# A change to a kernel

A Trainium2 kernel in raw Bass. Each change is traced through the code before it is run; then its result is given, and at the end why.

## The inputs

The reference program's inputs, by name, type and shape:

~~~text
x: float32 [8, 100, 256]
ctx_512: float32 [8, 361, 128]
L0_attn_Wk: float32 [256, 256]
L0_attn_bk: float32 [256]
L0_attn_Wv: float32 [256, 1024]
L0_attn_bv: float32 [1024]
L0_attn_Wf: float32 [1024, 256]
L0_attn_bf: float32 [256]
L0_xattn_Wq: float32 [256, 256]
L0_xattn_bq: float32 [256]
L0_xattn_Wk: float32 [128, 256]
L0_xattn_bk: float32 [256]
L0_xattn_Wv: float32 [128, 256]
L0_xattn_bv: float32 [256]
L0_ffn_W_shared: float32 [256, 256]
L0_ffn_b_shared: float32 [256]
L0_ffn_W_experts: float32 [8, 256, 256]
L0_ffn_b_experts: float32 [8, 256]
L0_ffn_W_router: float32 [8, 256]
L0_ffn_b_router: float32 [8]
L1_attn_w_qkv: float32 [768, 256]
L1_attn_w_proj: float32 [256, 256]
L1_attn_b_proj: float32 [256]
L1_xattn_Wq: float32 [256, 256]
L1_xattn_bq: float32 [256]
L1_xattn_Wk: float32 [128, 256]
L1_xattn_bk: float32 [256]
L1_xattn_Wv: float32 [128, 256]
L1_xattn_bv: float32 [256]
L1_xattn_Wo: float32 [256, 256]
L1_xattn_bo: float32 [256]
L1_ffn_centroids: float32 [8, 256]
L1_ffn_routing_bias: float32 [8]
L1_ffn_Wfc_r: float32 [8, 1024, 256]
L1_ffn_Wproj_r: float32 [8, 256, 1024]
L1_ffn_Wfc_sh: float32 [2, 1024, 256]
L1_ffn_Wproj_sh: float32 [2, 256, 1024]
L2_attn_w_qkv: float32 [256, 768]
L2_attn_b_qkv: float32 [768]
L2_attn_w_proj: float32 [256, 256]
L2_attn_b_proj: float32 [256]
L2_xattn_Wq: float32 [256, 1024]
L2_xattn_Wk: float32 [128, 1024]
L2_xattn_Wv: float32 [128, 1024]
L2_xattn_Wo: float32 [1024, 256]
L2_xattn_bo: float32 [256]
L2_ffn_w1_w: float32 [1024, 256]
L2_ffn_w1_s: float32 [1024]
L2_ffn_w2_w: float32 [1024, 256]
L2_ffn_w2_s: float32 [1024]
L2_ffn_h1_w: float32 [1024, 1024]
L2_ffn_h1_s: float32 [1024]
L2_ffn_h2_w: float32 [1024, 1024]
L2_ffn_h2_s: float32 [1024]
L2_ffn_w3_w: float32 [256, 1024]
L2_ffn_w3_s: float32 [256]
L3_attn_Wq: float32 [256, 256]
L3_attn_Wk: float32 [256, 64]
L3_attn_Wv: float32 [256, 64]
L3_attn_Wo: float32 [256, 256]
L3_xattn_Wq: float32 [256, 256]
L3_xattn_Wkv: float32 [512, 128]
L3_xattn_Wo: float32 [256, 256]
L3_ffn_gru_w_ih: float32 [3072, 256]
L3_ffn_gru_w_hh: float32 [3072, 1024]
L3_ffn_expr_w: float32 [1024, 256]
L3_ffn_ctx_w: float32 [1024, 256]
L3_ffn_ctx_b: float32 [1024]
L3_ffn_gate_w: float32 [8, 512, 256]
L3_ffn_up_w: float32 [8, 512, 256]
L3_ffn_down_w: float32 [8, 256, 512]
L3_ffn_shared_gate_w: float32 [512, 256]
L3_ffn_shared_up_w: float32 [512, 256]
L3_ffn_shared_down_w: float32 [256, 512]
~~~

## The kernel

This version passes the check below. Parts that the changes do not touch are left out, as marked.

~~~python
from contextlib import ExitStack, contextmanager
import numpy as np
import concourse.bass as bass
from concourse import mybir
F32 = mybir.dt.float32
I32 = mybir.dt.int32
ACT = mybir.ActivationFunctionType
ALU = mybir.AluOpType
AX = mybir.AxisListType.X
B, S, D, E = 8, 100, 256, 8
T = B * S
P = 128
C = D // P
NK, KR, KC = 361, 121, 3
NKP = KR * KC
CTX = 128
H = 16
HD = D // H
F1, E1 = 1024, 10
F2 = 1024
F3, E3 = 512, 9
G, ED = 1024, 128
HALF = T // 2
EPS = 1e-5
MASKED = -1e30
def packing(*items):
    at, where = 0, {}
    for name, n in items:
        where[name] = (at, n)
        at += n
    return where, at
CONST, CONST_N = packing(("ident", P), ("rank", E), ("causal", S), ("window", S), ("cos", S), ("sin", S), ("m1_even", 1), ("m1_odd", 1), ("m4_even", 1), ("m4_odd", 1), ("ones", P),
                          ("ones8", 32))
WA, WA_N = packing(
# ... lines 35 to 40 left out
WB, WB_N = packing(
# ... lines 42 to 44 left out
WC, WC_N = packing(
    ("wq", C * 512), ("wqs", C * 512), ("wk", C * 512), ("wks", C * 512), ("wv", C * 512), ("wo", 4 * D),
    ("x_wq", C * 512), ("x_wk", 512), ("x_wv", 512), ("x_wo", 4 * D))
AT_WA = 0
AT_WB = 0
AT_WC = WB_N
AT_WORK = 21500
AT_FW = 34300
AT_WORK2 = 38396
ARENA = 42750
assert WA_N <= AT_WORK and WB_N + WC_N <= AT_WORK
LAP_A = dict(d_evac=20, a_evac=44, s_exp=12, xn=6, gate_d=2, gate_e=1, turn=1, p_ready=10, gelu=1, o_ready=1)
LAP_B = dict(d_evac=14, a_evac=32, s_exp=10, xn=2, p_ready=10)
LAP_C = dict(d_evac=10, a_evac=30, s_exp=10, xn=2, p_ready=10, rotated=2)
# ... lines 59 to 61 left out
    per.update(d_full=per["d_evac"], a_full=per["a_evac"])
    if "s_exp" in per:
        per.update(s_full=per["s_exp"], s_max=per["s_exp"])
class Count:
    def __init__(self, eng, sems):
        self.eng, self.sems = eng, sems
        self.before, self.now = dict(d_evac=2, a_evac=2, s_exp=2), {}
        self.lap, self.per, self.parity = None, {}, {"d": 0, "a": 0, "s": 0}
    def add(self, key, n=1):
        self.now[key] = self.now.get(key, 0) + n
        return self.now[key]
    def got(self, key):
        return self.now.get(key, 0)
    def value(self, key, n):
        value = self.before.get(key, 0) + n
        assert value > 0, (key, value)
        if self.lap is not None and self.per.get(key, 0):
            return self.lap * self.per[key] + value
        return value
    def wait(self, key, n):
        self.eng.wait_ge(self.sems[key], self.value(key, n))
    def next(self, key, n=1):
        self.wait(key, self.add(key, n))
    @contextmanager
    def laps(self, laps, per):
        for key, n in self.now.items():
            self.before[key] = self.before.get(key, 0) + n
        self.now, self.per = {}, per
        with self.eng.Fori(0, laps) as lap:
            self.lap = lap
            yield lap
        wrong = {key: n for key, n in self.now.items() if per.get(key) != n}
        assert not wrong, (wrong, self.now)
        for key, n in per.items():
            self.before[key] = self.before.get(key, 0) + laps * n
        self.now, self.lap, self.per = {}, None, {}
def build(nc, dram, out):
    with ExitStack() as ctx:
        def sb(name, shape):
            return ctx.enter_context(nc.sbuf_tensor(name, shape, F32))
        def scratch(name, shape):
            return nc.dram_tensor(name, shape, F32, kind="Internal").ap()
        X = sb("X", [S, B * D])
        XN = sb("XN", [S, B * D])
        XNT = sb("XNT", [P, C, T])
# ... lines 107 to 122 left out
        banks = ctx.enter_context(nc.psum_tensor("banks", [P, 8, 512], F32))
        turned = scratch("turned", (B, D * S))
        history = scratch("history", (B, S, G))
        def cut(pack, base, name, *dims):
            at, n = pack[name]
            a = arena[:, base + at:base + at + n]
            if len(dims) == 1:
                a = a.rearrange("p (k n) -> p k n", k=dims[0])
            return a
        def cst(name):
            at, n = CONST[name]
            return const[:, at:at + n]
        ident, ones, ones8 = cst("ident"), cst("ones"), cst("ones8")[0:1, :]
        at = AT_WORK
        def work(n):
            nonlocal at
            a = arena[:, at:at + n]
            at += n
            return a
# ... lines 142 to 171 left out
        whh = arena[:, 0:24576].rearrange("p (k j n) -> p k j n", k=8, j=4)
        wih = arena[:, 24576:30720].rearrange("p (k j n) -> p k j n", k=2, j=4)
        g0 = 30720
        def gru(n):
            nonlocal g0
            a = arena[:, g0:g0 + n]
            g0 += n
            return a
        h = gru(512).rearrange("p (i n) -> p i n", i=2)
        hT = gru(256).rearrange("p (c q) -> p c q", c=2)
        xt = gru(128).rearrange("p (i k q) -> p i k q", i=2, k=2)
        rz = gru(512)
        omz = gru(256)
        zh = gru(256)
        cand = gru(256)
        t1 = gru(256)
# ... lines 188 to 192 left out
        R = arena[0:S, 2048:2048 + 2 * G].rearrange("p (i g) -> p i g", i=2)
# ... lines 194 to 201 left out
        names = (
            "d_full", "d_evac", "a_full", "a_evac", "s_full", "s_max", "s_exp",
            "xn", "p_ready", "gelu", "o_ready", "rotated", "root_in", "root_out", "gate_d", "gate_e", "turn", "v_step", "a_step", "silu", "xt_zero", "phase", "raw",
            "rz_full", "n_full", "x_used", "x_slice", "rz_done", "n_in", "n_done", "h_new", "h_turned", "h_back",
            "pen_in", "R_used", "zeroed",
            "l_const", "l_x", "l_ctx", "l_wa", "l_wb", "l_wc", "l_fc", "l_pj", "l_rb", "l_w2", "l_s0", "l_s1",
            "l_s2", "l_s3", "l_w3", "l_gru", "l_cw", "l_h0", "l_h1", "l_gu", "l_dn", "l_ew", "l_R0", "l_R1",
            "o_turn", "l_out")
        sem = {name: ctx.enter_context(nc.semaphore(name)) for name in names}
        block = ctx.enter_context(nc.Block())
        RING = {"d": 4, "a": 6}
        MARK = {}
        def narrow(hh):
            return (hh, [(64 * (hh % 4 // 2), 64, hh // 4 + 4 * (hh % 2), hh // 4)])
        SELF = [[[narrow(4 * c + j) for c in range(4)] for j in (2 * u, 2 * u + 1)] for u in range(2)]
        CROSS = [[[narrow(hh)] for hh in (2 * u, 2 * u + 1)] for u in range(8)]
        WIDE = [[[(hh, [(64 * (hh % 2), 64, hh // 2, hh // 2)])] for hh in (2 * u, 2 * u + 1)] for u in range(8)]
        WHOLE = [[[(0, [(0, P, 0, 0), (0, P, 1, 1)])]]]
        def outputs_of(units, g, hh, w):
            if w == 32:
                return 32 * (hh % 4), hh // 4, g == 0, g == len(units) - 1
            if units is SELF:
                return 64 * (hh % 2), hh // 4, True, True
            return 64 * (hh % 2), hh // 2 % 4, g % 4 == 0, g % 4 == 3
        def probs_of(unit_slot, bank, keys):
            return (probs_s if keys == S else probs_x)[:, unit_slot, bank]
        def wa(name, *k):
            return cut(WA, AT_WA, name, *k)
        def wb(name, *k):
            return cut(WB, AT_WB, name, *k)
        def wc(name, *k):
            return cut(WC, AT_WC, name, *k)
        def like(dst, src):
            return src if len(dst.shape) == 2 else src.rearrange("p (a b) -> p a b", a=dst.shape[1])
        def per_column(bias, n, width):
            return bias[:, 0:n].unsqueeze(2).to_broadcast([P, n, width])
        @block.tensor
        def _(pe):
            n = Count(pe, sem)
            def open_unit(ring):
                n.wait(ring + "_evac", n.got(ring + "_evac") - 1)
                bank = RING[ring] + n.parity[ring]
                n.parity[ring] ^= 1
                return banks[:, bank, :], n.add(ring + "_evac")
            def evacuated(ring, unit=None):
                n.wait(ring + "_evac", n.got(ring + "_evac") if unit is None else unit)
            def full(ring, last):
                last.then_inc(sem[ring + "_full"], 1)
            def turn_rows(ring, src, chunks):
                u, k = open_unit(ring)
                for c in range(chunks):
                    last = nc.tensor.transpose(u[:, c * S:(c + 1) * S], src[:, c * P:(c + 1) * P], ident[0:S, 0:S])
                full(ring, last)
                return k
            def features(ring, w, lo, hi):
                u, k = open_unit(ring)
                for i, c in enumerate(range(lo, hi)):
                    for kk in range(C):
                        last = nc.tensor.matmul(u[:, i * S:(i + 1) * S], w[:, kk, c * P:(c + 1) * P], xnT[:, kk, :],
                                                start=kk == 0, stop=kk == C - 1)
                full(ring, last)
                return k
            def tokens(ring, parts, cols, bias=None):
                u, k = open_unit(ring)
                for i, (a, b) in enumerate(parts):
                    last = nc.tensor.matmul(u[0:S, 0:cols], a, b, start=i == 0, stop=bias is None and i == len(parts) - 1)
                if bias is not None:
                    last = nc.tensor.matmul(u[0:S, 0:cols], ones[0:1, 0:S], bias, start=False, stop=True)
                full(ring, last)
                return k
            def project(ring, w, lo, cols, bias=None):
                return tokens(ring, [(xnT[:, kk, :], w[:, kk, lo:lo + cols]) for kk in range(C)], cols, bias)
            def context_keys(w, chunks, rings):
                for c in range(chunks):
                    ring = rings[c % len(rings)]
                    u, _ = open_unit(ring)
                    full(ring, nc.tensor.matmul(u[:, 0:NK], w[:, c * P:(c + 1) * P], ctx_now[:, 0:NK], start=True, stop=True))
# ... lines 279 to 292 left out
            def scores(unit, keys):
                n.wait("s_exp", n.got("s_exp") - 1)
                slot = n.parity["s"]
                n.parity["s"] ^= 1
                for m in range(len(unit[0])):
                    for i, bank in enumerate(unit):
                        parts = bank[m][1]
                        for q, (r, w, cq, ck) in enumerate(parts):
                            last = nc.tensor.matmul(banks[0:S, 2 * slot + i, m * keys:(m + 1) * keys], qT[r:r + w, cq, :],
                                                    kT[r:r + w, ck, 0:keys], start=q == 0, stop=q == len(parts) - 1)
                last.then_inc(sem["s_full"], 1)
                return slot, n.add("s_exp")
# ... lines 305 to 338 left out
            def attention_whole():
                evacuated("a")
                evacuated("d")
                slot, done = scores(WHOLE[0], NK)
                n.wait("s_exp", done)
                u, k = open_unit("a")
                for c in range(KC):
                    last = nc.tensor.transpose(u[0:KR, c * S:(c + 1) * S], probs_x[:, slot, 0, c * KR:(c + 1) * KR], ident[0:S, 0:S])
                full("a", last)
                evacuated("a", k)
                tokens("d", [(pT[0:KR, 0, c, :], v[0:KR, c, 0:D]) for c in range(KC)], D)
                evacuated("d")
            def out_rows(chunks, w, bias):
                tokens("d", [(oT[:, c, :], w[:, c, :]) for c in range(chunks)], D, bias)
            def stay_warm(bank, count):
                for _ in range(count):
                    nc.tensor.matmul(bank[:, 0:P], ident, ident, start=True, stop=True, skip_group_check=True)
            def free_bank(ring):
                n.wait(ring + "_evac", n.got(ring + "_evac") - 1)
                return banks[:, RING[ring] + n.parity[ring], :]
            def normed(idle_products=14):
                stay_warm(free_bank("a"), idle_products)
                n.next("xn")
                evacuated("a", turn_rows("a", xn, C))
            pe.wait_ge(sem["l_const"], 16)
            pe.wait_ge(sem["l_wa"], 16)
            with n.laps(B, LAP_A) as lap:
                normed()
# ... lines 367 to 374 left out
                features("d", wa("x_wq", C), 0, 2)
                pe.wait_ge(sem["l_ctx"], 16 * lap + 16)
                context_keys(wa("x_wk"), C, "a")
                context_values(wa("x_wv"), D, wa("r_x_bv"), "a")
# ... lines 379 to 404 left out
                stay_warm(free_bank("a"), 18)
                pe.wait_ge(sem["turn"], 16 * lap + 16)
                turn_rows("a", o, C)
                evacuated("a")
# ... lines 409 to 415 left out
            def turn_all():
                n.next("xn")
                for b in range(B):
                    turn_rows("a", XN[:, b * D:], C)
                evacuated("a")
            def all_features(ring, parts, half):
                u, k = open_unit(ring)
                for i, (w, x) in enumerate(parts):
                    last = nc.tensor.matmul(u[:, 0:HALF], w, x[:, half * HALF:(half + 1) * HALF],
                                            start=i == 0, stop=i == len(parts) - 1)
                full(ring, last)
                return k
            def down(hid, w, chunks):
                for b in range(B):
                    tokens("d", [(hid[:, f, b * S:(b + 1) * S], w[:, f, :]) for f in range(chunks)], D)
            def router_rows(w):
                u, _ = open_unit("d")
                for b in range(B):
                    for kk in range(C):
                        last = nc.tensor.matmul(u[0:S, b * E:(b + 1) * E], XNT[:, kk, b * S:(b + 1) * S], w[:, kk, :],
                                                start=kk == 0, stop=kk == C - 1)
                full("d", last)
            turn_all()
            pe.wait_ge(sem["l_rb"], 32)
            router_rows(cent[:, :].rearrange("p (k e) -> p k e", k=C))
            MARK["F1"] = {key: n.value(key, n.got(key)) for key in ("d_evac", "a_evac")}
            with n.laps(E1, LAP_F1) as e:
                pe.wait_ge(sem["l_fc"], 16 * e + 16)
                for f in range(8):
                    for half in range(2):
                        all_features("a", [(fc[:, kk, f * P:(f + 1) * P], XNT[:, kk, :]) for kk in range(C)], half)
                evacuated("a")
                pe.wait_ge(sem["l_pj"], 16 * e + 16)
                down(h0T, pj, 8)
            pe.wait_ge(sem["l_wb"], 16)
            pe.wait_ge(sem["l_wc"], 16)
            with n.laps(B, LAP_B) as lap:
                normed()
# ... lines 454 to 460 left out
                features("d", wb("x_wq", C), 4, 8)
                pe.wait_ge(sem["l_ctx"], 16 * lap + 16 * (B + 1))
                context_keys(wb("x_wk"), 8, "da")
                context_values(wb("x_wv"), 1024, None, "adaada")
                attention(WIDE, NK, 64)
                out_rows(8, wb("x_wo", 8), wb("r_x_bo")[0:1, :])
            turn_all()
            pe.wait_ge(sem["l_w2"], 48)
            for f in range(8):
                for half in range(2):
# ... lines 471 to 474 left out
            for i in range(16):
                source = h0T if i < 8 else h1T
                if i == 8:
                    evacuated("a")
                pe.wait_ge(sem["l_s%d" % (i % 4)], 16 * (i // 4 + 1))
                for half in range(2):
                    k = all_features("a", [(slots[i % 4][:, kk, :], source[:, kk, :]) for kk in range(8)], half)
                MARK["slots"].append(n.value("a_evac", k))
            evacuated("a")
            pe.wait_ge(sem["l_w3"], 32)
            down(h0T, w3, 8)
            with n.laps(B, LAP_C) as lap:
# ... lines 487 to 495 left out
                features("a", wc("x_wq", C), 0, 4)
                pe.wait_ge(sem["l_ctx"], 16 * lap + 16 * (2 * B + 1))
                context_keys(wc("x_wk"), 4, "da")
                context_values(wc("x_wv"), 512, None, "a")
                attention(CROSS, NK, 32)
                out_rows(4, wc("x_wo", 4), None)
            turn_all()
            pe.wait_ge(sem["l_cw"], 32)
            pe.wait_ge(sem["zeroed"], 1)
            u, k = open_unit("d")
            for j in range(4):
                for kk in range(C):
                    nc.tensor.matmul(u[32 * j:32 * j + 32, 0:256], mean[:, kk, :], cw[:, kk, 256 * j:256 * j + 256],
                                     start=kk == 0, stop=False, skip_group_check=True)
                last = nc.tensor.matmul(u[32 * j:32 * j + 32, 0:256], ones8, cb[0:1, 256 * j:256 * j + 256],
                                        start=False, stop=True, skip_group_check=True)
            full("d", last)
            def turn_state(i):
                pt = banks[:, 4, :]
                for c in range(2):
                    last = nc.tensor.transpose(pt[:, c * P:(c + 1) * P], h[:, i, c * P:(c + 1) * P], ident[:, :])
                last.then_inc(sem["h_back"], 1)
            def x_part(i):
                for kk in range(C):
                    for j in range(4):
                        nc.tensor.matmul(banks[32 * j:32 * j + 32, i, :], xt[:, i, kk, :], wih[:, kk, j, 0:512],
                                         start=kk == 0, stop=False, skip_group_check=True)
                for kk in range(C):
                    for j in range(4):
                        last = nc.tensor.matmul(banks[32 * j:32 * j + 32, 2 + i, 256:512], xt[:, i, kk, :], wih[:, kk, j, 512:768],
                                                start=kk == 0, stop=False, skip_group_check=True)
                last.then_inc(sem["x_used"], 1)
            pe.wait_ge(sem["l_gru"], 32)
            pe.wait_ge(sem["x_slice"], 1)
            x_part(0)
            pe.wait_ge(sem["h_new"], 1)
            turn_state(1)
            with pe.Fori(0, S // 2) as t:
                for i in range(2):
                    pe.wait_ge(sem["h_turned"], 2 * t + i + 1)
                    for kk in range(8):
                        for j in range(4):
                            last = nc.tensor.matmul(banks[32 * j:32 * j + 32, i, :], hT[:, kk % 2, 32 * (kk // 2):32 * (kk // 2) + 32],
                                                    whh[:, kk, j, 0:512], start=False, stop=kk == 7, skip_group_check=True)
                    last.then_inc(sem["rz_full"], 1)
                    for kk in range(8):
                        for j in range(4):
                            last = nc.tensor.matmul(banks[32 * j:32 * j + 32, 2 + i, 0:256], hT[:, kk % 2, 32 * (kk // 2):32 * (kk // 2) + 32],
                                                    whh[:, kk, j, 512:768], start=False, stop=kk == 7, skip_group_check=True)
                    last.then_inc(sem["n_full"], 1)
                    pe.wait_ge(sem["x_slice"], 2 * t + i + 2)
                    x_part(1 - i)
                    stay_warm(banks[:, 5, :], 8)
                    pe.wait_ge(sem["h_new"], 2 * t + i + 2)
                    turn_state(i)
            pe.wait_ge(sem["l_ew"], 16)
            pe.wait_ge(sem["h_turned"], S + 1)
            for b in range(B):
                for j in range(2):
                    tokens("a", [(XNT[:, kk, b * S:(b + 1) * S], ew[:, kk, 512 * j:512 * j + 512]) for kk in range(C)], 512)
            pe.wait_ge(sem["pen_in"], 1)
            u, k = open_unit("d")
            full("d", nc.tensor.matmul(u[0:S, 0:1], ones[0:S, 0:S], pen[:, 8:9], start=True, stop=True))
            MARK["F3"] = {key: n.value(key, n.got(key)) for key in ("d_evac", "a_evac")}
            with n.laps(E3, LAP_F3) as e:
                pe.wait_ge(sem["l_gu"], 16 * e + 16)
                for f in range(4):
                    for half in range(2):
                        all_features("a", [(gu3[:, 0, kk, f * P:(f + 1) * P], XNT[:, kk, :]) for kk in range(C)], half)
                        all_features("d", [(gu3[:, 1, kk, f * P:(f + 1) * P], XNT[:, kk, :]) for kk in range(C)], half)
                evacuated("d")
                pe.wait_ge(sem["l_dn"], 16 * e + 16)
                down(h3, dn3, 4)
        @block.scalar
        def _(act):
            n = Count(act, sem)
            def take():
                n.next("a_full")
                bank = RING["a"] + n.parity["a"]
                n.parity["a"] ^= 1
                n.add("a_evac")
                return banks[:, bank, :]
            def evac(dst, rows, cols, func=ACT.Copy, scale=1.0):
                nc.scalar.activation(dst, like(dst, take()[0:rows, 0:cols]), func, scale=scale).then_inc(sem["a_evac"], 1)
            def queries(src, even, odd):
                nc.scalar.activation(flat(qT, 0, 4), src[:, 0:4 * S], ACT.Copy, scale=cst(even))
                return nc.scalar.activation(flat(qT, 4, 8), src[:, 0:4 * S], ACT.Copy, scale=cst(odd))
            def flat(t, lo, hi):
                return t[:, lo:hi, :].rearrange("p k s -> p (k s)")
# ... lines 585 to 597 left out
            def attention(units, keys):
                size = sum(len(bank) for bank in units[0])
                for g, unit in enumerate(units[:2]):
                    exps(unit, keys, size * g)
                for g, unit in enumerate(units):
                    for i in range(len(unit)):
                        if keys == S:
                            evac(pT[0:S, i, 0:4, :], S, 4 * S)
                        else:
                            evac(pT[0:KR, i, 0:KC, :], KR, KC * S)
                    if g + 2 < len(units):
                        exps(units[g + 2], keys, size * (g + 2))
            def values(width, rings="a"):
                cols = min(width, 512)
                pieces = [(c, j) for c in range(KC) for j in range(0, width, cols)]
                per = 512 // cols
                for i in range(0, len(pieces), per):
                    if rings[i // per % len(rings)] == "a":
                        c, j = pieces[i]
                        m = len(pieces[i:i + per])
                        evac(v[0:KR, c:c + m, j:j + cols], KR, m * cols)
            act.wait_ge(sem["l_wa"], 16)
            with n.laps(B, LAP_A) as lap:
                evac(flat(xnT, 0, 2), P, 2 * S)
# ... lines 622 to 654 left out
            def turned_all():
                for b in range(B):
                    evac(XNT[:, :, b * S:(b + 1) * S], P, 2 * S)
            turned_all()
            act.wait_ge(sem["raw"], 1)
            nc.scalar.activation(small[:, 0:2], small[:, 14:16], ACT.Sigmoid).then_inc(sem["raw"], 1)
            n.wait("gate_d", n.add("gate_d"))
# ... lines 662 to 678 left out
            turned_all()
            act.wait_ge(sem["l_w2"], 48)
            for f in range(8):
                for half in range(2):
# ... lines 683 to 698 left out
                attention(SELF, S)
                evac(flat(xnT, 0, 2), P, 2 * S)
                queries(take(), "m4_even", "m4_odd").then_inc(sem["a_evac"], 1)
                for c in (1, 3):
                    evac(kT[:, c, :], P, NK)
                values(512)
                attention(CROSS, NK)
            turned_all()
            n.add("d_evac")
            with act.Fori(0, S // 2) as t:
                for i in range(2):
                    act.wait_ge(sem["rz_full"], 2 * t + i + 1)
                    act.wait_ge(sem["h_new"], 2 * t + i + 1)
                    nc.scalar.activation(rz[:, :], banks[:, i, :], ACT.Sigmoid).then_inc(sem["rz_done"], 1)
                    act.wait_ge(sem["n_in"], 2 * t + i + 1)
                    nc.scalar.activation(cand[:, :], t1[:, :], ACT.Tanh).then_inc(sem["n_done"], 1)
            for b in range(B):
                if b:
                    act.wait_ge(sem["R_used"], b)
                for j in range(2):
                    evac(ex[:, 512 * j:512 * j + 512], S, 512)
            for i, norms in enumerate((dots[:, 0:2], small[:, 7])):
                act.wait_ge(sem["root_in"], i + 1)
                nc.scalar.activation(norms, norms, ACT.Sqrt).then_inc(sem["root_out"], 1)
            n.wait("gate_d", n.add("gate_d"))
            nc.scalar.activation(small[:, 12, :, 0], small[:, 11, :, 0], ACT.Exp).then_inc(sem["gate_e"], 1)
            n.add("gate_e")
            n.add("d_evac")
# ... lines 727 to 732 left out
        def _(dve):
            n = Count(dve, sem)
            steps = [0]
            def step(ins):
                steps[0] += 1
                ins.then_inc(sem["v_step"], 1)
                dve.wait_ge(sem["v_step"], steps[0])
            def settle():
                step(nc.vector.memset(idle[:, 0:1], 0.0))
            signals = [1]
            def signal(key, by=1):
                signals[0] += 1
                nc.vector.memset(idle[:, signals[0]:signals[0] + 1], 0.0).then_inc(sem[key], by)
            @contextmanager
            def laps(count, per):
                dve.sem_clear(sem["v_step"])
                steps[0] = 0
                with n.laps(count, per) as lap:
                    yield lap
                    settle()
                    dve.sem_clear(sem["v_step"])
                    steps[0] = 0
            def take():
                n.next("d_full")
                bank = RING["d"] + n.parity["d"]
                n.parity["d"] ^= 1
                n.add("d_evac")
                return banks[:, bank, :]
            def emptied(last):
                last.then_inc(sem["d_evac"], 1)
            def own():
                n.wait("d_evac", n.got("d_evac"))
            def kernel_rows(u, chunks, width=S):
                return u[:, 0:chunks * width].rearrange("p (k s) -> p k s", k=chunks)
            def evac(dst, rows, cols):
                emptied(nc.vector.tensor_copy(dst, like(dst, take()[0:rows, 0:cols])))
            def biased(dst, chunks, bias, scale=1.0):
                u = take()
                emptied(nc.vector.scalar_tensor_tensor(dst, kernel_rows(u, chunks), scale, per_column(bias, chunks, S),
                                                       ALU.mult, ALU.add))
            def inverse_root(y, x, t):
                step(nc.vector.tensor_scalar(x, x, EPS, None, ALU.add))
                step(nc.vector.tensor_scalar(y.bitcast(I32), x.bitcast(I32), 1, None, ALU.arith_shift_right))
                step(nc.vector.tensor_scalar(y.bitcast(I32), y.bitcast(I32), -1.0, float(0x5F3759DF), ALU.mult, ALU.add))
                for _ in range(3):
                    if x.shape[1] == 1:
                        step(nc.vector.scalar_tensor_tensor(t, y, x, y, ALU.mult, ALU.mult))
                    else:
                        step(nc.vector.tensor_tensor(t, y, y, ALU.mult))
                        step(nc.vector.tensor_tensor(t, t, x, ALU.mult))
                    step(nc.vector.tensor_scalar(t, t, -0.5, 1.5, ALU.mult, ALU.add))
                    step(nc.vector.tensor_tensor(y, y, t, ALU.mult))
            def queries(bias, at):
                u = kernel_rows(take(), 4)
                for odd in range(2):
                    last = nc.vector.scalar_tensor_tensor(qT[:, 4 * odd:4 * odd + 4, :], u, cst("m4_odd" if odd else "m4_even"),
                                                          per_column(bias[:, at + 4 * odd:], 4, S), ALU.mult, ALU.add)
                emptied(last)
            def norm():
                step(nc.vector.bn_stats(stats[:, 0, 0:6], xb))
                step(nc.vector.bn_aggr(stats[:, 0, 6:8], stats[:, 0, 0:6]))
                inverse_root(rstd[:, 0:1], stats[:, 0, 7:8], rstd[:, 1:2])
                nc.vector.tensor_scalar(xn, xb, stats[:, 0, 6:7], rstd[:, 0:1], ALU.subtract, ALU.mult
                                        ).then_inc(sem["xn"], 1)
                n.add("xn")
# ... lines 798 to 841 left out
            def add_unit():
                u = take()
                emptied(nc.vector.tensor_tensor(xb, xb, u[0:S, 0:D], ALU.add))
                own()
# ... lines 846 to 872 left out
            nc.vector.memset(small[:, :, :, :], 0.0).then_inc(sem["a_evac"], 2)
            dve.wait_ge(sem["l_x"], 16)
            dve.wait_ge(sem["l_wa"], 16)
            dve.wait_ge(sem["l_const"], 16)
            for odd, mask in enumerate(("m4_even", "m4_odd")):
                step(nc.vector.tensor_scalar(bq4[:, 4 * odd:4 * odd + 4], wa("y_bq"), cst(mask), None, ALU.mult))
# ... lines 879 to 901 left out
                def ready(last):
                    last.then_inc(sem["gate_d"], 1)
                    n.next("gate_d")
# ... lines 905 to 947 left out
            def phase_over():
                signal("phase")
            phase_over()
            norm_all()
            step(nc.vector.tensor_tensor(X[:, :], X[:, :], XN[:, :], ALU.add))
            dve.wait_ge(sem["l_rb"], 32)
            u = take()
            raw = u[0:S, 0:B * E].rearrange("p (b e) -> p b e", b=B)
# ... lines 956 to 958 left out
            nc.vector.memset(gates[:, E:E1, :], 1.0).then_inc(sem["raw"], 1)
            dve.wait_ge(sem["raw"], 2)
            top_two(B, small[:, 0], small[:, 1], gates[:, 0:E, :].rearrange("p e b -> p b e"), step)
            def experts(lap_gate):
                step(nc.vector.tensor_copy(gate_now[:, :].unsqueeze(1), gates[:, bass.ds(lap_gate, 1), :]))
            def weighted():
                for b in range(B):
                    xs = X[:, b * D:(b + 1) * D]
                    emptied(nc.vector.scalar_tensor_tensor(xs, take()[0:S, 0:D], gate_now[:, b:b + 1], xs, ALU.mult, ALU.add))
# ... lines 968 to 971 left out
            phase_over()
            dve.wait_ge(sem["l_wb"], 16)
            for odd, mask in enumerate(("m4_even", "m4_odd")):
                step(nc.vector.tensor_scalar(bq4[:, 8 + 4 * odd:12 + 4 * odd], wb("bq"), cst(mask), None, ALU.mult))
# ... lines 976 to 993 left out
            norm_all()
            dve.wait_ge(sem["l_w2"], 48)
            for f in range(8):
                for half in range(2):
# ... lines 998 to 1000 left out
            n.add("a_evac", 32)
            dve.wait_ge(sem["l_w3"], 32)
            for b in range(B):
                xs = X[:, b * D:(b + 1) * D]
# ... lines 1005 to 1032 left out
                settle()
                step(nc.vector.tensor_copy(X[:, bass.ds(lap * D, D)], xb))
            phase_over()
            norm_all()
            step(nc.vector.memset(mean[:, :, :], 0.0))
            n.wait("a_evac", n.got("a_evac"))
            for kk in range(C):
                last = nc.vector.tensor_reduce(mean[:, kk, 0:B], XNT[:, kk, :].rearrange("p (b s) -> p b s", b=B), AX, ALU.add)
            step(last)
            nc.vector.tensor_scalar(mean[:, :, :], mean[:, :, :], 1.0 / S, None, ALU.mult).then_inc(sem["zeroed"], 1)
            emptied(nc.vector.tensor_copy(h[:, 1, :], take()[:, 0:256]))
            own()
            signal("h_new")
            for i in range(2):
                signal("l_h%d" % i, 64)
            dve.wait_ge(sem["h_back"], 1)
            nc.vector.tensor_copy(hT[:, :, :].rearrange("p c q -> p (c q)"), banks[:, 4, 0:256]).then_inc(sem["h_turned"], 1)
            dve.sem_clear(sem["v_step"])
            steps[0] = 0
            with dve.Fori(0, S // 2) as t:
                for i in range(2):
                    dve.wait_ge(sem["rz_done"], 2 * t + i + 1)
                    step(nc.vector.tensor_tensor(zh[:, :], rz[:, 256:512], h[:, 1 - i, :], ALU.mult))
                    step(nc.vector.tensor_scalar(omz[:, :], rz[:, 256:512], -1.0, 1.0, ALU.mult, ALU.add))
                    dve.wait_ge(sem["n_full"], 2 * t + i + 1)
                    step(nc.vector.tensor_tensor(t1[:, :], rz[:, 0:256], banks[:, 2 + i, 0:256], ALU.mult))
                    nc.vector.tensor_tensor(t1[:, :], t1[:, :], banks[:, 2 + i, 256:512], ALU.add).then_inc(sem["n_in"], 1)
                    dve.wait_ge(sem["n_done"], 2 * t + i + 1)
                    step(nc.vector.tensor_tensor(cand[:, :], cand[:, :], omz[:, :], ALU.mult))
                    dve.wait_ge(sem["l_h%d" % i], 64 * t + 64)
                    nc.vector.tensor_tensor(h[:, i, :], cand[:, :], zh[:, :], ALU.add).then_inc(sem["h_new"], 1)
                    dve.wait_ge(sem["h_back"], 2 * t + i + 2)
                    nc.vector.tensor_copy(hT[:, :, :].rearrange("p c q -> p (c q)"), banks[:, 4, 0:256]).then_inc(sem["h_turned"], 1)
                settle()
                dve.sem_clear(sem["v_step"])
                steps[0] = 0
            eight = lambda a: a.rearrange("p (e d) -> p e d", d=ED)
            dve.wait_ge(sem["h_turned"], S + 1)
            for b in range(B):
                dve.wait_ge(sem["l_R%d" % (b % 2)], 16 * (b // 2 + 1))
                rb = R[:, b % 2, :]
                step(nc.vector.tensor_tensor(prod, rb, rb, ALU.mult))
                step(nc.vector.tensor_reduce(dots[:, 0, b, :], eight(prod), AX, ALU.add))
                for s_ in range(1, E):
                    m = E - s_
                    step(nc.vector.tensor_tensor(prod[:, 0:m * ED], rb[:, 0:m * ED], rb[:, s_ * ED:], ALU.mult))
                    step(nc.vector.tensor_reduce(gram[:, b, s_:s_ + (m - 1) * (E + 1) + 1:E + 1], eight(prod[:, 0:m * ED]), AX, ALU.add))
                    step(nc.vector.tensor_copy(gram[:, b, E * s_:E * s_ + (m - 1) * (E + 1) + 1:E + 1], gram[:, b, s_:s_ + (m - 1) * (E + 1) + 1:E + 1]))
                n.wait("a_evac", n.add("a_evac", 2))
                step(nc.vector.tensor_tensor(prod, ex, ex, ALU.mult))
                step(nc.vector.tensor_reduce(dots[:, 1, b, :], eight(prod), AX, ALU.add))
                nc.vector.tensor_tensor(prod, ex, rb, ALU.mult).then_inc(sem["R_used"], 1)
                dve.wait_ge(sem["R_used"], b + 1)
                step(nc.vector.tensor_reduce(dots[:, 2, b, :], eight(prod), AX, ALU.add))
            t = lambda i: small[:, i]
            step(nc.vector.tensor_copy(gram[:, :, 0:E * E:E + 1], dots[:, 0]))
            signal("root_in")
            dve.wait_ge(sem["root_out"], 1)
            step(nc.vector.tensor_scalar(t(2), dots[:, 0], 1e-12, None, ALU.max))
            step(nc.vector.reciprocal(t(3), t(2)))
# ... lines 1093 to 1108 left out
            nc.vector.tensor_reduce(t7, g3, AX, ALU.add).then_inc(sem["root_in"], 1)
            dve.wait_ge(sem["root_out"], 2)
            step(nc.vector.tensor_scalar(t(7), t(7), 1e-12, None, ALU.max))
            step(nc.vector.reciprocal(t(7), t(7)))
# ... lines 1113 to 1133 left out
        def _(pool):
            pool.wait_ge(sem["zeroed"], 1)
            nc.gpsimd.memset(xt[:, :, :, :], 0.0).then_inc(sem["xt_zero"], 1)
            pool.wait_ge(sem["xt_zero"], 1)
            by_s = XNT[:, :, :].rearrange("p k (b s) -> p k b s", b=B)
            nc.gpsimd.tensor_copy(xt[:, 0, :, 0:B], by_s[:, :, :, 0]).then_inc(sem["x_slice"], 1)
            nc.gpsimd.tensor_copy(xt[:, 1, :, 0:B], by_s[:, :, :, 1]).then_inc(sem["x_slice"], 1)
            with pool.Fori(0, S // 2 - 1) as t:
                for i in range(2):
# ... lines 1143 to 1145 left out
            pool.wait_ge(sem["x_used"], S - 1)
            nc.gpsimd.tensor_copy(xt[:, 0, :, 0:B], by_s[:, :, :, S - 1]).then_inc(sem["x_slice"], 1)
        @block.sync
        def _(sp):
            def load(dst, name, s, n=16):
                sp.dma_start(dst, dram[name]).then_inc(sem[s], n)
# ... lines 1152 to 1156 left out
            def context(lap, first):
                sp.dma_start(ctx_now[:, :], ctxs[bass.ds(lap, 1)].rearrange("o p k -> (o p) k")).then_inc(sem["l_ctx"], 16)
# ... lines 1159 to 1193 left out
                sp.dma_start(arena[:, 1024 * (i % 4):1024 * (i % 4) + 1024], hh_[i]).then_inc(sem["l_s%d" % (i % 4)], 16)
            with sp.Fori(0, B) as lap:
                sp.wait_ge(sem["s_exp"], lap * LAP_C["s_exp"] + n.before["s_exp"] + B * LAP_B["s_exp"])
                context(lap, 2 * B)
            sp.wait_ge(sem["phase"], 4)
            load(arena[:, 0:24576], "whh", "l_gru")
            load(arena[:, 24576:30720], "wih", "l_gru")
            load(arena[:, AT_WORK2:AT_WORK2 + 2048], "ctx_w", "l_cw")
            load(cb[0:1, :], "ctx_b", "l_cw")
            by_group = history.rearrange("b s (j u) -> s j b u", j=4)
            with sp.Fori(0, S // 2) as t:
                for i in range(2):
                    sp.wait_ge(sem["h_new"], 2 * t + i + 2)
                    for j in range(4):
                        sp.dma_start(by_group[bass.ds(2 * t + i, 1), j].rearrange("o b u -> (o b) u"), h[32 * j:32 * j + B, i, :]
                                     ).then_inc(sem["l_h%d" % i], 16)
            sp.wait_ge(sem["h_turned"], S + 1)
            load(arena[:, 0:2048], "ew", "l_ew")
            sp.wait_ge(sem["l_h0"], 64 * (S // 2 + 1))
            sp.wait_ge(sem["l_h1"], 64 * (S // 2 + 1))
            for b in range(B):
                if b >= 2:
                    sp.wait_ge(sem["R_used"], b - 1)
                sp.dma_start(R[:, b % 2, :], history[b]).then_inc(sem["l_R%d" % (b % 2)], 16)
            gus = dram["gu"].rearrange("(e p) n -> e p n", e=E3)
            dns = dram["dn"].rearrange("(e p) n -> e p n", e=E3)
            with sp.Fori(0, E3) as e:
                sp.wait_ge(sem["a_evac"], e * LAP_F3["a_evac"] + MARK["F3"]["a_evac"])
                sp.wait_ge(sem["d_evac"], e * LAP_F3["d_evac"] + MARK["F3"]["d_evac"] - 8)
# ... lines 1223 to 1228 left out
def rows_first(w):
    k, m = w.shape
    return np.ascontiguousarray(w.reshape(k // P, P, m).transpose(1, 0, 2).reshape(P, -1))
def pad_heads(w):
    w = w.reshape(-1, H, HD)
    out = np.zeros((w.shape[0], H, 32), w.dtype)
    out[:, :, :HD] = w
    return out.reshape(w.shape[0], H * 32)
def columns(bias):
    return np.ascontiguousarray(bias.reshape(-1, P).T)
def pack(where, total, parts):
    out = np.zeros((P, total), np.float32)
    for name, (at, m) in where.items():
        a = parts[name]
        a = a.reshape(1, -1) if a.ndim == 1 else a
        assert a.shape[1] == m, (name, a.shape, m)
        out[:a.shape[0], at:at + m] = a
    return out
def constants():
# ... lines 1248 to 1257 left out
    return dict(
        ident=np.eye(P, dtype=np.float32), rank=np.tile(E - np.arange(E, dtype=np.float32), (P, 1)),
# ... lines 1260 to 1262 left out
        ones8=np.tile((np.arange(32) < B).astype(np.float32), (P, 1)))
def layouts(a):
# ... lines 1265 to 1307 left out
    return dict(
        const=pack(CONST, CONST_N, constants()), x=a["x"], ctxT=context.reshape(B * CTX, NKP),
        WA=pack(WA, WA_N, wa), WB=pack(WB, WB_N, wb), WC=pack(WC, WC_N, wc),
# ... lines 1311 to 1316 left out
        whh=g(t("gru_w_hh")), wih=g(t("gru_w_ih")), ctx_w=rows_first(t("ctx_w").T), ctx_b=t("ctx_b")[None],
        ew=rows_first(t("expr_w").T), gu=np.concatenate(gate_up, 0),
        dn=stack(list(t("down_w")) + [t("shared_down_w")]))
def kernel(**inputs):
    import concourse.bacc as _bacc
    from concourse.bass_utils import run_bass_kernel_spmd as _run
    nc = _bacc.Bacc("TRN2", target_bir_lowering=False, num_devices=1)
    arrays = {name: np.ascontiguousarray(m) for name, m in layouts({k: np.asarray(m) for k, m in inputs.items()}).items()}
    dram = {name: nc.dram_tensor(name, m.shape, F32, kind="ExternalInput").ap() for name, m in arrays.items()}
    out = nc.dram_tensor("out", (B, S, D), F32, kind="ExternalOutput").ap()
    build(nc, dram, out)
    return _run(nc, [arrays], core_ids=[0]).results[0]["out"]
~~~

## The check

Each version is built for the chip and then run in the instruction-level simulator with its race detector on. The run must end, and the outputs must be finite and agree with the reference within bounds. A version can fail by a data race, a semaphore race, a deadlock, NaN or inf, wrong values, a read of memory that it has not written, or a refusal by the build. The simulator fills memory that was never written with NaN and refuses most reads of bytes that still belong to an earlier tile.

## Change 1, to the kernel above

~~~diff
--- before.py
+++ after.py
@@ -225,6 +225,8 @@
             return 64 * (hh % 2), hh // 2 % 4, g % 4 == 0, g % 4 == 3
         def probs_of(unit_slot, bank, keys):
             return (probs_s if keys == S else probs_x)[:, unit_slot, bank]
+        def n_bank(i, c):
+            return 2 + i + 4 * c
         def wa(name, *k):
             return cut(WA, AT_WA, name, *k)
         def wb(name, *k):
@@ -510,46 +512,52 @@
                 last = nc.tensor.matmul(u[32 * j:32 * j + 32, 0:256], ones8, cb[0:1, 256 * j:256 * j + 256],
                                         start=False, stop=True, skip_group_check=True)
             full("d", last)
-            def turn_state(i):
-                pt = banks[:, 4, :]
-                for c in range(2):
-                    last = nc.tensor.transpose(pt[:, c * P:(c + 1) * P], h[:, i, c * P:(c + 1) * P], ident[:, :])
-                last.then_inc(sem["h_back"], 1)
+            def turn_half(i, c):
+                nc.tensor.transpose(banks[:, 4 + c, 0:P], h[:, i, c * P:(c + 1) * P], ident[:, :]).then_inc(sem["h_back"], 1)
             def x_part(i):
                 for kk in range(C):
                     for j in range(4):
                         nc.tensor.matmul(banks[32 * j:32 * j + 32, i, :], xt[:, i, kk, :], wih[:, kk, j, 0:512],
                                          start=kk == 0, stop=False, skip_group_check=True)
-                for kk in range(C):
-                    for j in range(4):
-                        last = nc.tensor.matmul(banks[32 * j:32 * j + 32, 2 + i, 256:512], xt[:, i, kk, :], wih[:, kk, j, 512:768],
-                                                start=kk == 0, stop=False, skip_group_check=True)
+                for c in range(2):
+                    for kk in range(C):
+                        for j in range(4):
+                            last = nc.tensor.matmul(banks[32 * j:32 * j + 32, n_bank(i, c), P:2 * P], xt[:, i, kk, :],
+                                                    wih[:, kk, j, 512 + c * P:512 + (c + 1) * P],
+                                                    start=kk == 0, stop=False, skip_group_check=True)
                 last.then_inc(sem["x_used"], 1)
             pe.wait_ge(sem["l_gru"], 32)
             pe.wait_ge(sem["x_slice"], 1)
             x_part(0)
-            pe.wait_ge(sem["h_new"], 1)
-            turn_state(1)
+            pe.wait_ge(sem["h_new"], 2)
+            for c in range(2):
+                turn_half(1, c)
+            halves = [kk for c in range(2) for kk in range(c, 8, 2)]
             with pe.Fori(0, S // 2) as t:
                 for i in range(2):
-                    pe.wait_ge(sem["h_turned"], 2 * t + i + 1)
-                    for kk in range(8):
+                    for kk in halves:
+                        if kk < 2:
+                            pe.wait_ge(sem["h_turned"], 4 * t + 2 * i + kk + 1)
                         for j in range(4):
                             last = nc.tensor.matmul(banks[32 * j:32 * j + 32, i, :], hT[:, kk % 2, 32 * (kk // 2):32 * (kk // 2) + 32],
                                                     whh[:, kk, j, 0:512], start=False, stop=kk == 7, skip_group_check=True)
                     last.then_inc(sem["rz_full"], 1)
-                    for kk in range(8):
-                        for j in range(4):
-                            last = nc.tensor.matmul(banks[32 * j:32 * j + 32, 2 + i, 0:256], hT[:, kk % 2, 32 * (kk // 2):32 * (kk // 2) + 32],
-                                                    whh[:, kk, j, 512:768], start=False, stop=kk == 7, skip_group_check=True)
-                    last.then_inc(sem["n_full"], 1)
+                    for c in range(2):
+                        for kk in halves:
+                            for j in range(4):
+                                last = nc.tensor.matmul(banks[32 * j:32 * j + 32, n_bank(i, c), 0:P],
+                                                        hT[:, kk % 2, 32 * (kk // 2):32 * (kk // 2) + 32],
+                                                        whh[:, kk, j, 512 + c * P:512 + (c + 1) * P], start=False, stop=kk == 7,
+                                                        skip_group_check=True)
+                        last.then_inc(sem["n_full"], 1)
+                    pe.wait_ge(sem["h_new"], 4 * t + 2 * i + 3)
+                    turn_half(i, 0)
                     pe.wait_ge(sem["x_slice"], 2 * t + i + 2)
                     x_part(1 - i)
-                    stay_warm(banks[:, 5, :], 8)
-                    pe.wait_ge(sem["h_new"], 2 * t + i + 2)
-                    turn_state(i)
+                    pe.wait_ge(sem["h_new"], 4 * t + 2 * i + 4)
+                    turn_half(i, 1)
             pe.wait_ge(sem["l_ew"], 16)
-            pe.wait_ge(sem["h_turned"], S + 1)
+            pe.wait_ge(sem["h_turned"], 2 * S + 2)
             for b in range(B):
                 for j in range(2):
                     tokens("a", [(XNT[:, kk, b * S:(b + 1) * S], ew[:, kk, 512 * j:512 * j + 512]) for kk in range(C)], 512)
@@ -708,10 +716,11 @@
             with act.Fori(0, S // 2) as t:
                 for i in range(2):
                     act.wait_ge(sem["rz_full"], 2 * t + i + 1)
-                    act.wait_ge(sem["h_new"], 2 * t + i + 1)
+                    act.wait_ge(sem["h_new"], 4 * t + 2 * i + 2)
                     nc.scalar.activation(rz[:, :], banks[:, i, :], ACT.Sigmoid).then_inc(sem["rz_done"], 1)
-                    act.wait_ge(sem["n_in"], 2 * t + i + 1)
-                    nc.scalar.activation(cand[:, :], t1[:, :], ACT.Tanh).then_inc(sem["n_done"], 1)
+                    for c in range(2):
+                        act.wait_ge(sem["n_in"], 4 * t + 2 * i + c + 1)
+                        nc.scalar.activation(cand[:, c * P:(c + 1) * P], t1[:, c * P:(c + 1) * P], ACT.Tanh).then_inc(sem["n_done"], 1)
             for b in range(B):
                 if b:
                     act.wait_ge(sem["R_used"], b)
@@ -1042,11 +1051,14 @@
             nc.vector.tensor_scalar(mean[:, :, :], mean[:, :, :], 1.0 / S, None, ALU.mult).then_inc(sem["zeroed"], 1)
             emptied(nc.vector.tensor_copy(h[:, 1, :], take()[:, 0:256]))
             own()
-            signal("h_new")
+            signal("h_new", 2)
             for i in range(2):
                 signal("l_h%d" % i, 64)
-            dve.wait_ge(sem["h_back"], 1)
-            nc.vector.tensor_copy(hT[:, :, :].rearrange("p c q -> p (c q)"), banks[:, 4, 0:256]).then_inc(sem["h_turned"], 1)
+            def keep_half(c):
+                nc.vector.tensor_copy(hT[:, c, :], banks[:, 4 + c, 0:P]).then_inc(sem["h_turned"], 1)
+            for c in range(2):
+                dve.wait_ge(sem["h_back"], c + 1)
+                keep_half(c)
             dve.sem_clear(sem["v_step"])
             steps[0] = 0
             with dve.Fori(0, S // 2) as t:
@@ -1054,20 +1066,27 @@
                     dve.wait_ge(sem["rz_done"], 2 * t + i + 1)
                     step(nc.vector.tensor_tensor(zh[:, :], rz[:, 256:512], h[:, 1 - i, :], ALU.mult))
                     step(nc.vector.tensor_scalar(omz[:, :], rz[:, 256:512], -1.0, 1.0, ALU.mult, ALU.add))
-                    dve.wait_ge(sem["n_full"], 2 * t + i + 1)
-                    step(nc.vector.tensor_tensor(t1[:, :], rz[:, 0:256], banks[:, 2 + i, 0:256], ALU.mult))
-                    nc.vector.tensor_tensor(t1[:, :], t1[:, :], banks[:, 2 + i, 256:512], ALU.add).then_inc(sem["n_in"], 1)
-                    dve.wait_ge(sem["n_done"], 2 * t + i + 1)
-                    step(nc.vector.tensor_tensor(cand[:, :], cand[:, :], omz[:, :], ALU.mult))
-                    dve.wait_ge(sem["l_h%d" % i], 64 * t + 64)
-                    nc.vector.tensor_tensor(h[:, i, :], cand[:, :], zh[:, :], ALU.add).then_inc(sem["h_new"], 1)
-                    dve.wait_ge(sem["h_back"], 2 * t + i + 2)
-                    nc.vector.tensor_copy(hT[:, :, :].rearrange("p c q -> p (c q)"), banks[:, 4, 0:256]).then_inc(sem["h_turned"], 1)
+                    for c in range(2):
+                        us = slice(c * P, (c + 1) * P)
+                        dve.wait_ge(sem["n_full"], 4 * t + 2 * i + c + 1)
+                        step(nc.vector.tensor_tensor(t1[:, us], rz[:, us], banks[:, n_bank(i, c), 0:P], ALU.mult))
+                        nc.vector.tensor_tensor(t1[:, us], t1[:, us], banks[:, n_bank(i, c), P:2 * P], ALU.add
+                                                ).then_inc(sem["n_in"], 1)
+                        if c == 1:
+                            dve.wait_ge(sem["h_back"], 4 * t + 2 * i + 3)
+                            keep_half(0)
+                        dve.wait_ge(sem["n_done"], 4 * t + 2 * i + c + 1)
+                        step(nc.vector.tensor_tensor(cand[:, us], cand[:, us], omz[:, us], ALU.mult))
+                        if c == 0:
+                            dve.wait_ge(sem["l_h%d" % i], 64 * t + 64)
+                        nc.vector.tensor_tensor(h[:, i, us], cand[:, us], zh[:, us], ALU.add).then_inc(sem["h_new"], 1)
+                    dve.wait_ge(sem["h_back"], 4 * t + 2 * i + 4)
+                    keep_half(1)
                 settle()
                 dve.sem_clear(sem["v_step"])
                 steps[0] = 0
             eight = lambda a: a.rearrange("p (e d) -> p e d", d=ED)
-            dve.wait_ge(sem["h_turned"], S + 1)
+            dve.wait_ge(sem["h_turned"], 2 * S + 2)
             for b in range(B):
                 dve.wait_ge(sem["l_R%d" % (b % 2)], 16 * (b // 2 + 1))
                 rb = R[:, b % 2, :]
@@ -1203,11 +1222,11 @@
             by_group = history.rearrange("b s (j u) -> s j b u", j=4)
             with sp.Fori(0, S // 2) as t:
                 for i in range(2):
-                    sp.wait_ge(sem["h_new"], 2 * t + i + 2)
+                    sp.wait_ge(sem["h_new"], 4 * t + 2 * i + 4)
                     for j in range(4):
                         sp.dma_start(by_group[bass.ds(2 * t + i, 1), j].rearrange("o b u -> (o b) u"), h[32 * j:32 * j + B, i, :]
                                      ).then_inc(sem["l_h%d" % i], 16)
-            sp.wait_ge(sem["h_turned"], S + 1)
+            sp.wait_ge(sem["h_turned"], 2 * S + 2)
             load(arena[:, 0:2048], "ew", "l_ew")
             sp.wait_ge(sem["l_h0"], 64 * (S // 2 + 1))
             sp.wait_ge(sem["l_h1"], 64 * (S // 2 + 1))
~~~

### Trace

1. The diff, in order.
- `n_bank(i, c)` gives banks 2, 3 for c=0 and 6, 7 for c=1.
- `turn_half` replaces `turn_state`: half c goes to bank 4+c, one `h_back` each.
- `x_part` puts the n gate's x product in columns P:2P of two banks.
- The recurrent products follow `halves`, with two `n_full` per step. The warm-up on bank 5 goes.
- ACT does two Tanh halves. DVE halves t1, cand and h, and `keep_half` copies into hT.
- SP and the final waits are renumbered.

2. Values and indices. `halves` is 0,2,4,6,1,3,5,7. `hT[:, kk % 2, 32 * (kk // 2):...]` pairs chunk c with group j, as before. The last element is 7, so `stop=kk == 7` still falls last. Columns `512 + c * P` cover 512:768 over both halves. Each hT half is [128,128], as is `banks[:, 4 + c, 0:P]`. Every output stays within one bank.

3. Do the accumulation bits survive the split? `x_part(0)` starts banks 0, 2 and 6 in each quadrant j with kk=0, and kk=1 adds. The Trainium skill's PSUM page says that a start clears the bits of the whole 2 KiB bank in the written quadrants, and that a later product overwrites where the bit is clear. Columns 0:P of banks 2 and 6 are therefore clear, kk=0 of the h product overwrites there, and the other seven add. No second start reaches these banks before `n_full`, because `x_part(1 - i)` uses the other pair. The sums hold.

4. First ownership of the banks. Banks 6 and 7 belong to ring a. `turn_all` ends in `evacuated("a")`, so ACT has emptied both before `x_part(0)` writes bank 6, and bank 7 is first written in step 0. Banks 4 and 5 belong to ring d. DVE empties the context unit, calls `own()`, then `signal("h_new", 2)`. PE waits for `h_new` 2 before `turn_half(1, 0)`. Earlier d units were evacuated earlier on DVE. Both banks are free.

5. Counts, with s = 2t+i.
- `h_new` starts at 2 and reaches 2s+3 and 2s+4. PE waits `4 * t + 2 * i + 3` and `+ 4`; SP waits 2s+4; ACT waits 2s+2, the previous h.
- `h_back` starts at 2. DVE waits 2s+3 and 2s+4, which are the two turns of the step.
- `h_turned` starts at 2. PE waits 2s+1 before kk=0 and 2s+2 before kk=1.
- `n_full`, `n_in` and `n_done` reach 2s+1 and 2s+2 and are awaited as `4 * t + 2 * i + c + 1`.
At s=0 the pairs are h_new 3,4; h_back 3,4; h_turned 1,2. At s=51 (t=25, i=1) h_new is 105,106 and h_turned is 103,104. At s=99 h_new is 201,202 and h_turned ends at 202 = `2 * S + 2`, the three final waits.

6. Can the new order lock? In step 0 PE issues rz, n half 0 and n half 1 without needing new DVE work. DVE does half 0, ACT does Tanh half 0, and DVE writes h and raises `h_new` to 3. DVE's half 1 waits for `n_full` 2, already issued, then `h_back` 3. PE's `turn_half(i, 0)` stands before the `x_slice` wait and needs only `h_new` 3, so `h_back` 3 arrives. DVE then finishes h, PE passes `x_slice` s+2 and turns half 1. At the last step `x_slice` must be 101: 2 initial, 98 in the pool loop if each pass gives one per i, 1 final. Pool lines 1143 to 1145 are left out, but neither their semaphores nor the order of `x_used` changes. `l_h` needs 64t+64: 64 signalled plus 64 per earlier pass, whose DMAs wait only on complete earlier h. There is no cycle.

7. Is hT overwritten early? `keep_half(0)` now sits in the middle of the step. It follows `n_full` 2s+2, raised by the last product that reads hT; the TensorE page says that matmuls complete in program order. It also follows `h_back` 2s+3. `keep_half(1)` is later. The next step's kk=0 waits for half 0 and kk=1 for half 1. Closed.

8. Banks 4 and 5 across steps. `turn_half(i, 0)` overwrites what the last `keep_half(0)` read; PE already passed `h_turned` 2s+2, after both copies of step s-1. The same wait covers bank 5. Before the loop, while DVE reads bank 4, PE may write bank 5: different banks, so no collision.

9. Banks 0 to 3, 6 and 7 within a step. For i=0 DVE reads bank 2 while PE may write bank 6 half 1, and DVE reads bank 6 only after `n_full` 2s+2. `x_part(1)` writes 1, 3 and 7 during DVE's reads of 2 and 6. The previous readers of 3 and 7 (DVE) and of 1 (ACT) finished before `h_turned` 2s+2: DVE waited for `rz_done` and stepped through t1. The final t1 add raises `n_in`, ACT answers with `n_done`, and DVE waits for it. No pair meets.

10. SBUF hazards between ACT and DVE. Tanh half 1 writes `cand[:, P:2P]`; the unstepped h add of half 0 reads only columns 0:P. Before the next cand half 0 is written, ACT has passed `h_new` 2s+2 of that step, so both adds are done. rz is replaced after that same wait, and its last DVE reads were stepped. Inside DVE, the first t1 product is stepped before the add, and cand times omz before the h add. The next zh reads h after `h_back` 2s+4 of the previous step, which PE raises only after both h adds completed. Same-engine reads are therefore covered by real waits, as the VectorE page requires.

11. h against DMA and transposes. SP waits for both halves before storing. DVE waits for `l_h` at c == 0, before either half is rewritten. PE's transposes of the same slot ended one full pass earlier. `idle` needs no more columns, since the number of signals is unchanged. `settle()` and the clear of `v_step` keep every step already awaited.

12. Leaving the loop. The last `x_part(0)` leaves products in banks 0, 2 and now 6, with `stop=False` and `skip_group_check=True`. `tokens("a", ...)` later starts in banks 6 and 7 without that option. Does stale state matter? Numerically no: kk=0 has start and overwrites all 512 columns in the rows used. PE order covers the writes, and `h_turned` 202 covers DVE's last read of bank 7. Whether a check remembers a skipped open group is not printed. The x columns were already read by DVE with no stop of their own, but the h products had given a stop in the same bank before that read. A small doubt stays here.

13. Operand legality. DVE's t1 instructions each take one PSUM input and one SBUF input, and all start at partition 0. No GpSimd or DMA access to PSUM is added. fp32 transposes into fp32 banks stay as before.

14. Weighing. No fault was found in order, counts or values. The riskiest new access is the mid-step `keep_half(0)` over hT, closed by `dve.wait_ge(sem["n_full"], 4 * t + 2 * i + c + 1)` at c=1 together with the `h_back` wait. The remaining doubt is the open group in bank 6. The forecast is that this version should pass.

Verdict before the run: it passes the check (chance of passing: 88 in 100).

### Result

The version passed the check.

## Why change 1 passed

A near version failed with a data race:

~~~text
PsumBankConflict: PSUM bank conflict (core 0): DVE READ(banks) and the earlier PE WRITE(banks) both use PSUM bank 2, partitions 0-31, and nothing orders them: the earlier instruction is PE instruction #8515 and engine DVE is only synchronized with PE instructions through #8486.
Prior Instruction I-2655 :  PE Matmult out=[dt.float32@banks_set+1152:[[4096, 32], [1, 128]]] in=[dt.float32@arena_set+22144:[[42750, 128], [1, 128]], dt.float32@arena_set+31456:[[42750, 128], [1, 32]]] start_tensor_calc=False stop_tensor_calc=True tile_size=(128, 32) tile_position=(0, 0) 
[cut]
~~~

From that version to this one:

~~~diff
--- before.py
+++ after.py
@@ -226,4 +226,6 @@
         def probs_of(unit_slot, bank, keys):
             return (probs_s if keys == S else probs_x)[:, unit_slot, bank]
+        def n_bank(i, c):
+            return 2 + i + 4 * c
         def wa(name, *k):
             return cut(WA, AT_WA, name, *k)
@@ -518,8 +520,10 @@
                         nc.tensor.matmul(banks[32 * j:32 * j + 32, i, :], xt[:, i, kk, :], wih[:, kk, j, 0:512],
                                          start=kk == 0, stop=False, skip_group_check=True)
-                for kk in range(C):
-                    for j in range(4):
-                        last = nc.tensor.matmul(banks[32 * j:32 * j + 32, 2 + i, 256:512], xt[:, i, kk, :], wih[:, kk, j, 512:768],
-                                                start=kk == 0, stop=False, skip_group_check=True)
+                for c in range(2):
+                    for kk in range(C):
+                        for j in range(4):
+                            last = nc.tensor.matmul(banks[32 * j:32 * j + 32, n_bank(i, c), P:2 * P], xt[:, i, kk, :],
+                                                    wih[:, kk, j, 512 + c * P:512 + (c + 1) * P],
+                                                    start=kk == 0, stop=False, skip_group_check=True)
                 last.then_inc(sem["x_used"], 1)
             pe.wait_ge(sem["l_gru"], 32)
@@ -542,5 +546,5 @@
                         for kk in halves:
                             for j in range(4):
-                                last = nc.tensor.matmul(banks[32 * j:32 * j + 32, 2 + i, c * P:(c + 1) * P],
+                                last = nc.tensor.matmul(banks[32 * j:32 * j + 32, n_bank(i, c), 0:P],
                                                         hT[:, kk % 2, 32 * (kk // 2):32 * (kk // 2) + 32],
                                                         whh[:, kk, j, 512 + c * P:512 + (c + 1) * P], start=False, stop=kk == 7,
@@ -1066,6 +1070,6 @@
                         us = slice(c * P, (c + 1) * P)
                         dve.wait_ge(sem["n_full"], 4 * t + 2 * i + c + 1)
-                        step(nc.vector.tensor_tensor(t1[:, us], rz[:, us], banks[:, 2 + i, us], ALU.mult))
-                        nc.vector.tensor_tensor(t1[:, us], t1[:, us], banks[:, 2 + i, D + c * P:D + (c + 1) * P], ALU.add
+                        step(nc.vector.tensor_tensor(t1[:, us], rz[:, us], banks[:, n_bank(i, c), 0:P], ALU.mult))
+                        nc.vector.tensor_tensor(t1[:, us], t1[:, us], banks[:, n_bank(i, c), P:2 * P], ALU.add
                                                 ).then_inc(sem["n_in"], 1)
                         if c == 1:
~~~

The easiest place to break it is the start of DVE's half 0. `n_full` 1 now releases the first t1 product while PE is still issuing half 1 of the same gate. The version holds because `return 2 + i + 4 * c` puts half 0 in bank 2 or 3 and half 1 in bank 6 or 7, so DVE's read and PE's writes are in different banks.

The near version wrote both halves into bank `2 + i`, at columns `c * P:(c + 1) * P`. Its message names PE instruction #8515 writing at `banks_set+1152`, which is bank 2, column 128, partitions 0-31. The weight offset 22144 is kk=7, j=0, c=1. That is the 29th product of half 1, and DVE is synchronized only through #8486, 29 instructions earlier, likely the one that raised `n_full` for half 0. The DVE read is likely the t1 product of half 0; the printed message does not show that instruction.

Disjoint columns do not help. The deciding rule is stated by the message and by the Trainium skill's page on PSUM: two engines may not use one bank and 32-partition quadrant unordered. In the kernel before the change, a single `n_full` followed all the h products of the gate, so DVE read only after PE had finished that bank.

The trace in hindsight. The forecast was right. Step 9 decided it: "DVE reads bank 2 while PE may write bank 6 half 1" is exactly the pair that the near version put in one bank.

Step 9 is false in "`x_part(1)` writes 1, 3 and 7 during DVE's reads of 2 and 6". `x_part(1)` stands after the wait for `h_new` 4t+2i+3, which follows the half-0 reads through `n_in` and `n_done`, so only the reads of bank 6 can overlap. The conclusion stands.

The counts in steps 5 and 6 recount correctly, 202 and 101 included. Step 6 guessed one `x_slice` per i from left-out pool lines, and the pass agrees with it. The pass settles step 12's doubt about open groups in bank 6 for the build and simulator; a chip was not run.

To carry over. When one completion signal is split so that a VectorE reader starts on the first half while TensorE writes the second, check that the halves lie in different PSUM banks, since disjoint columns of one bank and quadrant still collide.
